# A change to a kernel

A Trainium2 kernel in raw Bass for eight cores. Each change is traced through the code before it is run; then its result is given, and at the end why.

## The inputs

From the reference program:

~~~python
kernel_name = 'mk_seq_postln_d1_jaxref_4096_177d2c'
~~~

The reference program's inputs, by name, type and shape, before any split over the cores:

~~~text
L0_attn_hidden_states: float32 [8, 2048, 4096]
L0_attn_in_proj_w: float32 [10304, 4096]
L0_attn_conv_weight: float32 [6144, 4]
L0_attn_conv_bias: float32 [6144]
L0_attn_dt_bias: float32 [64]
L0_attn_A_log: float32 [64]
L0_attn_D: float32 [64]
L0_attn_norm_weight: float32 [4096]
L0_attn_out_proj_w: float32 [4096, 4096]
L0_ffn_W_up: float32 [4096, 4096]
L0_ffn_gate_w: float32 [4, 4096]
L0_ffn_expert_bias: float32 [4]
L0_ffn_lora_A: float32 [4, 8, 4096]
L0_ffn_lora_B: float32 [4, 4096, 8]
~~~

## The kernel

This version passes the check below. Parts that the changes do not touch are left out, as marked.

~~~python
import contextlib
import numpy as np
import concourse.bass as bass
import concourse.mybir as mybir
from concourse.bass_utils import run_bass_kernel_spmd
F32 = mybir.dt.float32
BF16 = mybir.dt.bfloat16
AF = mybir.ActivationFunctionType
ALU = mybir.AluOpType
AX = mybir.AxisListType
O_BIG = 0
O_W = 131072
O_PH = 147456
O_HL = O_PH
O_TAB = O_PH + 4096
O_HBC = O_PH + 8192
O_XBC = O_PH + 14464
O_STATE = O_PH + 20608
O_SBF = O_PH + 22656
O_DTXS = O_PH + 24704
O_XTM = O_PH + 26752
O_YN = O_PH + 29312
O_YTMP = O_PH + 31360
O_YXD = O_PH + 35456
O_DM = O_PH + 39552
O_MW = O_PH + 43648
O_SCM = O_PH + 45696
O_SCG = O_PH + 49792
O_CACC = O_PH + 50304
O_EVAC = O_PH + 52352
O_STM = O_PH + 56448
O_C = O_PH + 58880
ARENA_F32 = 53184
class Steps:
    def __init__(self, sem, names):
        self.sem, self.names = sem, names.split()
    def at(self, n, name):
        return n * len(self.names) + self.names.index(name) + 1
    def all(self, n):
        return n * len(self.names)
class Seq:
    def __init__(self, sem):
        self.sem, self.n = sem, 0
    def inc(self, inst):
        inst.then_inc(self.sem, 1)
        self.n += 1
def build_mamba(L=2048):
    DM, II, CONV = 4096, 4096, 6144
    NCH = L // 128
    NBG = L // 256
    HP = L + 32
    GW = 8 * NCH
    TT = 512
    NT = L // TT
    nc = bass.Bass("TRN2", target_bir_lowering=False)
    stack = contextlib.ExitStack()
    def din(name, r, c):
        return nc.dram_tensor(name, [r, c], F32, kind="ExternalInput").ap().tensor
    def dint(name, r, c, dt):
        return nc.dram_tensor(name, [r, c], dt, kind="Internal").ap().tensor
# ... lines 61 to 84 left out
    out_fm = nc.dram_tensor("out_fm", [DM, L], F32, kind="ExternalOutput").ap().tensor
    def rows(t, w, r0, nr, c0, ncol):
        return bass.AP(t, r0 * w + c0, [[w, nr], [1, ncol]])
    ar32 = stack.enter_context(nc.sbuf_tensor("AR", [128, ARENA_F32], F32))
    ar16 = ar32.bitcast(BF16)
    PS = [stack.enter_context(nc.psum_tensor(f"PS{i}", [128, 512], F32)) for i in range(7)]
    PT = stack.enter_context(nc.psum_tensor("PT", [128, 512], F32))
    PB = PT.bitcast(BF16)
    PSA, PSB, PSC, PSD, PSE, PSF, PSG = PS
    def f32v(byte, n, p0=0, np_=128):
        return ar32[p0:p0 + np_, byte // 4:byte // 4 + n]
    def bfv(byte, n, p0=0, np_=128):
        return ar16[p0:p0 + np_, byte // 2:byte // 2 + n]
    def f32ap(byte, dims):
        return bass.AP(ar32, byte // 4, [[ARENA_F32, 128]] + dims)
    def bfap(byte, dims):
        return bass.AP(ar16, byte // 2, [[2 * ARENA_F32, 128]] + dims)
# ... lines 102 to 108 left out
    O_EB = O_C + 2368
# ... lines 110 to 117 left out
    O_NEGA, O_DTB, O_DREP = O_C + 3776, O_C + 4032, O_C + 4288
# ... lines 119 to 121 left out
    def xsl(tt, dc):
        return bfv(O_BIG + tt * 32768 + dc * 1024, 512)
    wbf = [bfv(O_W, 4096), bfv(O_W + 8192, 4096)]
    evac = [bfv(O_EVAC + 1024 * i, 512) for i in range(4)]
    O_T = [O_XBC + 4096 * i for i in range(8)]
# ... lines 127 to 132 left out
    def heads_rep(byte):
        return f32ap(byte, [[8, 8], [0, NCH], [1, 8]])
    def hl(c):
        return bfv(O_HL + c * 256, 128)
    def head_col(byte, h):
        return bass.AP(ar16, byte // 2 + h, [[2 * ARENA_F32, 128], [0, 128]])
    def tab_col(q, c, h):
        return f32v(O_TAB + (h // 8 % 2) * 16 * GW + (q * GW + c * 8 + h % 8) * 4, 1)
    def tab_rep(q, c, g):
        return f32ap(O_TAB + (g % 2) * 16 * GW + (q * GW + c * 8) * 4, [[1, 8], [0, 64]])
    def d_rep(g):
        return f32ap(O_DREP + g * 32, [[1, 8], [0, 64]])
    def hbcs(kb, cc, k, n=256):
        return bfv(O_HBC + kb % 2 * 3120 + (cc * 260 + k) * 2, n)
    def xbc(kb, cc, t0, n):
        return bfv(O_XBC + kb % 2 * 3072 + (cc * 256 + t0) * 2, n)
    state = f32v(O_STATE, 512)
    stm = f32v(O_STM, 512)
    sbf = [bfv(O_SBF + 1024 * i, 512) for i in range(2)]
    dtxs = [bfv(O_DTXS + 1024 * i, 512) for i in range(2)]
    xbtm = [bfv(O_XTM + 1280 * i, 640) for i in range(2)]
    xtm = [bfv(O_XTM + 1280 * i, 512) for i in range(2)]
    btm = [bfv(O_XTM + 1280 * i + 1024, 128) for i in range(2)]
    yn = [bfv(O_YN + 1024 * i, 512) for i in range(2)]
    ytmp = [f32v(O_YTMP + 2048 * i, 512) for i in range(2)]
    yxd = [f32v(O_YXD + 2048 * i, 512) for i in range(2)]
    dm_w = [f32v(O_DM + 2048 * i, 512) for i in range(2)]
    m_w = [bfv(O_MW + 1024 * i, 512) for i in range(2)]
    scm = [bfv(O_SCM + i * 256, 128) for i in range(16)]
    scg = [bfv(O_SCG + 256 * i, 128) for i in range(2)]
    cacc = [f32v(O_CACC + 1024 * i, 256) for i in range(2)]
    def ysl(tt, ic):
        return bfv(O_BIG + tt * 32768 + ic * 1024, 512)
    def zsl(oc):
        return f32v(O_BIG + oc * 2048, 512)
    o = O_PH
    xs = [f32v(o + 2048 * i, 512) for i in range(3)]
    rr = [f32v(o + 6144 + 2048 * i, 512) for i in range(3)]
    sq = [f32v(o + 12288 + 2048 * i, 512) for i in range(2)]
    acc1 = [f32v(o + 16384 + 2048 * i, 512) for i in range(2)]
    acc2 = [f32v(o + 20480 + 2048 * i, 512) for i in range(2)]
    mean = [f32v(o + 24576 + 2048 * i, 512) for i in range(2)]
    rstd = [f32v(o + 28672 + 2048 * i, 512) for i in range(2)]
    O_LR = o + 32768
    lr = [f32v(O_LR + 2048 * i, 512) for i in range(4)]
    gtile = [bfv(O_LR + 1024 * i, 512) for i in range(4)]
    ytile = [bfv(O_LR + 4096 + 1024 * i, 512) for i in range(4)]
    zb = bfv(O_LR + 8192, 512, 32, 32)
    O_LG = O_LR + 9216
    ohb = bfv(O_LG + 96, 16)
    bstT = bfv(O_LR + 9472, 4096, 32, 32)
    lgT = f32v(O_LR + 9472, 512, 0, 4)
    ohT = bfv(O_LR + 9472 + 2048, 512, 0, 4)
    zm = bfv(O_LR + 17664, 2048, 32, 32)
    O_AG = O_LR + 21760
    ag = bfv(O_AG, 2048)
    def sem(name):
        return stack.enter_context(nc.semaphore(name))
    d_cst, d_nw, d_cw, d_cb, d_zero = sem("d_cst"), sem("d_nw"), sem("d_cw"), sem("d_cb"), sem("d_zero")
    d_row = [sem(f"d_row{i}") for i in range(4)]
    d_x = [sem(f"d_x{i}") for i in range(NT)]
    d_wdt, d_tst = sem("d_wdt"), sem("d_tst")
    d_w = [sem(f"d_w{i}") for i in range(2)]
    d_ev = [sem(f"d_ev{i}") for i in range(4)]
    d_tab = [sem(f"d_tab{i}") for i in range(2)]
    d_hb = [sem(f"d_hb{i}") for i in range(2)]
    d_yn = [sem(f"d_yn{i}") for i in range(2)]
    d_gt = [sem(f"d_gt{i}") for i in range(4)]
    d_yt = [sem(f"d_yt{i}") for i in range(4)]
    d_pc, d_ag, d_bst = sem("d_pc"), sem("d_ag"), sem("d_bst")
    d_w2 = [sem(f"d_w2{i}") for i in range(2)]
    d_xs = [sem(f"d_xs{i}") for i in range(3)]
    d_rs = [sem(f"d_rs{i}") for i in range(3)]
    d_lr = [sem(f"d_lr{i}") for i in range(4)]
    d_lo = [sem(f"d_lo{i}") for i in range(4)]
    v_cst, p_cst, a_cst, g_cst = sem("v_cst"), sem("p_cst"), sem("a_cst"), sem("g_cst")
    p_mm, v_ev = sem("p_mm"), sem("v_ev")
    p_dt, a_dt = sem("p_dt"), sem("a_dt")
    VB = Steps(sem("v_tab"), "x one dtp a L S d ca")
    AB = Steps(sem("a_tab"), "abs exp ln eL eS ed")
    p_tab, p_lfm, v_hl, v_a2 = sem("p_tab"), sem("p_lfm"), sem("v_hl"), sem("v_a2")
    a_tap, v_conv, a_conv = sem("a_tap"), sem("v_conv"), sem("a_conv")
    PA = Steps(sem("p_a"), "tr m0 m1")
    VA = Steps(sem("v_a"), "min0 min1 scg scm0 scm1")
    AA = Steps(sem("a_a"), "xtm e0 e1")
    GA = Steps(sem("g_a"), "sbf dtxs")
    PY = Steps(sem("p_y"), "inter intra upd")
    VY = Steps(sem("v_y"), "eL y st")
    AY = Steps(sem("a_y"), "sq ln exp yr")
    GY = Steps(sem("g_y"), "xd stm yxd")
    v_seq = Seq(sem("v_seq"))
    VS_free = sem("v_ones")
    a_gt, v_gt = sem("a_gt"), sem("v_gt")
    p_g, v_r, v_acc, a_sq, g_acc = sem("p_g"), sem("v_r"), sem("v_acc"), sem("a_sq"), sem("g_acc")
    p_st, a_std = sem("p_st"), sem("a_std")
    VS = Steps(sem("v_st"), "mean sq var eps rstd")
    v_sub, g_h, v_h, a_h, g_ag = sem("v_sub"), sem("g_h"), sem("v_h"), sem("a_h"), sem("g_ag")
    PH = Steps(sem("p_head"), "z lgT ohT sel")
    VH = Steps(sem("v_head"), "lg zb lgt max oh ohT zm")
    NU = NCH * 8
    NKB = NBG * 8
    tiles = []
    gates = iter(range(32))
    for g in range(8):
        tiles += [("h", 32 + g), ("h", 40 + g)] + [("h", g * 4 + k) for k in range(4)]
        if g > 0:
            tiles += [("g", next(gates)) for _ in range(3 + (g == 7))]
    tiles += [("g", ic) for ic in gates]
    order = [(i, it) for it in range(NT) for i in (0, 1)] + [(i, it) for i in range(2, 80) for it in range(NT)]
    NM = len(order)
# ... lines 243 to 246 left out
    def ev_count(s, m):
        return (m - s) // 4 + 1
    t_first = 4.0 * (hbc_done[0] + 1)
    t_unit = [t_first + 14 + (4.0 * NM - t_first - 20) / NU * u for u in range(NU)]
# ... lines 251 to 259 left out
    for u, t in enumerate(t_unit):
# ... lines 261 to 265 left out
        if kb + 1 < NKB:
            steps += [(t + 3 + 1.0 * k, 1, ("conv", (kb + 1) * 6 + u % 2 * 3 + k)) for k in range(3)]
        if u % 2 == 0 and kb + 2 < NKB:
            steps.append((t + 0.5, 1, ("hb", kb + 2)))
        if c == 2 and g < 7:
            steps.append((t, 1, ("tab", g + 1)))
    steps = [x for _, _, x in sorted(steps, key=lambda x: x[:2])]
    HT = NT // 2
    group = []
    for mat, tts in ((0, range(HT)), (0, range(HT, NT)), (1, range(HT))) + tuple(
            (1, (tt,)) for tt in range(HT, NT)):
        for oc in range(32):
            for tt in tts:
                group.append((mat, oc, tt))
    NG = len(group)
    first = {}
    last_of = {}
    tile_of = []
    for G, (mat, oc, tt) in enumerate(group):
        t = (mat, oc, G // (32 * HT) if G < 96 * HT else 3 + (G - 96 * HT) // 32)
        n = first.setdefault(t, (len(first), G))[0]
        last_of[n] = G
        tile_of.append(n)
    first = {n: G for n, G in first.values()}
    NTILE = len(first)
    end_of = {(mat, tt): G for G, (mat, oc, tt) in enumerate(group) if oc == 31}
    stat_at = {(mat, tt): min(G + 1, NG - 1) for (mat, tt), G in end_of.items()}
    jobs_at = {G: [] for G in range(NG)}
    tail_jobs = []
    G, room = 0, 0.0
    for j in range(64 * NT):
        k, tt = j // (32 * NT), j // 32 % NT
        if k == 1 and tt == NT - 1:
            tail_jobs.append(j)
            continue
        if G < stat_at[k, tt] + 2:
            G, room = stat_at[k, tt] + 2, 0.0
        step = 0.8 if k == 0 else 0.5
        room += step
        jobs_at[G].append(j)
        if room >= 1.0:
            room -= 1.0
            G += 1
    done_at = {j: G for G in jobs_at for j in jobs_at[G]}
    head_at = {done_at[32 * tt + 31] + 3: tt for tt in range(NT)}
    def job(j):
        return j // (32 * NT), j // 32 % NT, j % 32
    block = stack.enter_context(nc.Block())
    def sync_prog(e):
        e.dma_start(cst, rows(cst_in, 512, 0, 128, 0, 512)).then_inc(d_cst, 16)
        for i, (t, n) in enumerate(csrc):
            e.dma_start(crow[i], rows(t, n, 0, 1, 0, n)).then_inc(d_row[i], 16)
        e.dma_start(nw_s, rows(nw_in, 32, 0, 128, 0, 32)).then_inc(d_nw, 16)
        e.dma_start(cw_s, rows(cw_in, 192, 0, 128, 0, 192)).then_inc(d_cw, 16)
        e.dma_start(cb_s, rows(cb_in, 48, 0, 128, 0, 48)).then_inc(d_cb, 16)
        e.wait_ge(g_cst, 1)
        e.dma_start(bass.AP(hbc_sp, 28, [[HP, 128], [128 * HP, 48], [1, 4]]),
                    bfap(O_HBC, [[4, 48], [1, 4]])).then_inc(d_zero, 16)
        for kind, *n in steps:
            if kind == "ev":
                m, = n
                i, it = order[m]
                k, t = tiles[i]
                e.wait_ge(v_ev, m + 1)
                dst = rows(hbc_sp, HP, t * 128, 128, 32 + it * TT, TT) if k == "h" else rows(
                    gate_sp, L, t * 128, 128, it * TT, TT)
                e.dma_start(dst, evac[m % 4]).then_inc(d_ev[m % 4], 16)
            elif kind == "T1":
                e.wait_ge(VB.sem, VB.at(0, "ca"))
                e.wait_ge(AB.sem, AB.at(0, "ed"))
                for q, t in enumerate((t_dtp, t_eL, t_eS, t_s1)):
                    e.dma_start(rows(tab_sp, 8 * GW, q * 128, 128, 0, 8 * GW), t).then_inc(d_tst, 16)
            elif kind == "tab":
                g, = n
                if g == 0:
                    e.wait_ge(d_tst, 64)
                elif g >= 2:
                    e.wait_ge(VY.sem, VY.at((g - 1) * NCH - 1, "st"))
                    e.wait_ge(GY.sem, GY.at((g - 1) * NCH - 1, "stm"))
                e.dma_start(f32ap(O_TAB + g % 2 * 16 * GW, [[GW, 4], [1, GW]]),
                            bass.AP(tab_sp, g * GW, [[8 * GW, 128], [128 * 8 * GW, 4], [1, GW]])).then_inc(
                                d_tab[g % 2], 16)
            elif kind == "hb":
                kb, = n
                g, t0 = kb // NBG, kb % NBG * 256 + 29
# ... lines 351 to 360 left out
                e.dma_start(bfap(O_HBC + kb % 2 * 3120 + 4 * 520, [[260, 2], [1, 259]]),
                            bass.AP(hbc_sp, (32 + g) * 128 * HP + t0, [[HP, 128], [1024 * HP, 2], [1, 259]])).then_inc(
                                d_hb[kb % 2], 16)
            elif kind == "yn":
                u, = n
                g, c = u // NCH, u % NCH
                e.wait_ge(AY.sem, AY.at(u, "yr"))
                e.dma_start(rows(yn_sp, II, c * 128, 128, g * 512, 512), yn[u % 2]).then_inc(d_yn[u % 2], 16)
        e.wait_ge(GY.sem, GY.all(NU))
        e.wait_ge(VY.sem, VY.all(NU))
# ... lines 371 to 378 left out
        def load_w(n):
            mat, oc, tt = group[first[n]]
            if n >= 2:
                e.wait_ge(p_g, last_of[n - 2] + 1)
            e.dma_start(wbf[n % 2], rows((wo_bf, wu_bf)[mat], DM, oc * 128, 128, 0, DM)).then_inc(d_w2[n % 2], 16)
        def load_gate(n):
            tt, ic = n // 32, n % 32
            s4 = n % 4
            if n >= 4:
                e.wait_ge(v_gt, n - 3)
            e.dma_start(gtile[s4], rows(gate_sp, L, ic * 128, 128, tt * TT, TT)).then_inc(d_gt[s4], 16)
            e.dma_start(ytile[s4], rows(yn_sp, II, tt * TT, TT, ic * 128, 128), transpose=True).then_inc(d_yt[s4], 16)
        def load_res(G):
            mat, oc, tt = group[G]
            if G >= 3:
                e.wait_ge(v_r, G - 2)
            if mat == 1:
                j = tt * 32 + oc
                e.wait_ge(d_lo[j % 4], 16 * (j // 4 + 1))
            e.dma_start(xs[G % 3], rows((xt, h1f_sp)[mat], L, oc * 128, 128, tt * TT, TT)).then_inc(d_xs[G % 3], 16)
        def load_ln(j):
            k, tt, ic = job(j)
            if j >= 4:
                e.wait_ge(d_lo[j % 4], 16 * (j // 4))
                if k == 0 or j < 32 * NT + 4:
                    e.wait_ge(a_h, min(j - 3, 32 * NT))
            else:
                e.wait_ge(v_gt, 32 * NT)
            G = gidx[k, ic, tt]
            e.wait_ge(d_rs[G % 3], 16 * (G // 3 + 1))
            e.dma_start(lr[j % 4], rows((r_sp, z_sp)[k], L, ic * 128, 128, tt * TT, TT)).then_inc(d_lr[j % 4], 16)
        gidx = {g: G for G, g in enumerate((m, o_, t) for m, o_, t in group)}
        load_w(0)
        for n in range(4):
            load_gate(n)
        load_w(1)
        for n in range(4, 32 * HT):
            load_gate(n)
        load_res(0)
        load_res(1)
        ngate = 32 * HT
        for G in range(NG):
            n = tile_of[G]
            if first[n] == G and 1 <= n < NTILE - 1:
                load_w(n + 1)
            if G + 2 < NG:
                load_res(G + 2)
            if ngate < 32 * NT:
                load_gate(ngate)
                ngate += 1
            if G + 1 < NG:
                for j in jobs_at[G + 1]:
                    load_ln(j)
        for s in range(4):
            e.wait_ge(d_lo[s], 16 * 16 * NT)
    def pe_prog(e):
        e.wait_ge(v_cst, 1)
        e.wait_ge(a_cst, 1)
        for i in range(4):
            e.wait_ge(d_row[i], 16)
            e.wait_ge(v_cst, 7 + i)
            n = csrc[i][1]
            e.matmul(PSG[0:128, 0:n], onesrow, crow[i], start=True, stop=True).then_inc(p_cst, 1)
        e.wait_ge(v_cst, 11)
        e.wait_ge(d_wdt, 16)
        for kind, *n in steps:
            if kind == "mm":
                m, r = n
                i, it = order[m]
                if r == 0:
                    if i == 0:
                        e.wait_ge(d_x[it], 16 * 32)
                        if it > 0:
# ... lines 452 to 462 left out
                for dc in range(8 * r, 8 * r + 8):
                    mm = e.matmul(ps[0:128, 0:TT], wbf[i % 2][:, dc * 128:(dc + 1) * 128], xsl(it, dc),
                                  start=(dc == 0), stop=(dc == 31))
                if r == 3:
                    mm.then_inc(p_mm, 1)
            elif kind == "T1":
                e.wait_ge(VB.sem, VB.at(0, "a"))
                e.wait_ge(a_dt, NT)
# ... lines 471 to 473 left out
                mm.then_inc(p_tab, 1)
            elif kind == "F":
                k, = n
                e.wait_ge(v_a2, k + 1)
# ... lines 478 to 480 left out
                mm.then_inc(p_lfm, 1)
            elif kind == "A":
                u, = n
                g, c = u // NCH, u % NCH
# ... lines 485 to 527 left out
        for G, (mat, oc, tt) in enumerate(group):
# ... lines 529 to 546 left out
            for mat_s, tt_s in stat_at:
                if stat_at[mat_s, tt_s] == G:
                    n = mat_s * NT + tt_s
                    e.wait_ge(v_acc, end_of[mat_s, tt_s] + 1)
                    e.wait_ge(g_acc, end_of[mat_s, tt_s] + 1)
                    if n > 0:
                        e.wait_ge(VS.sem, VS.at(n - 1, "var"))
                    e.matmul(PSE[0:128, 0:TT], ones128, acc1[tt_s % 2], start=True, stop=True)
                    e.matmul(PSF[0:128, 0:TT], ones128, acc2[tt_s % 2], start=True, stop=True).then_inc(p_st, 1)
            if G in head_at:
                t = head_at[G]
# ... lines 558 to 576 left out
            if G - 3 in head_at:
                t = head_at[G - 3]
                e.wait_ge(VH.sem, VH.at(t, "ohT"))
                e.matmul(PSG[32:64, 0:TT], selTb, ohT, start=True, stop=True).then_inc(PH.sem, 1)
    def act_prog(e):
        e.wait_ge(d_row[0], 16)
        e.activation(crow[0], crow[0], AF.Exp).then_inc(a_cst, 1)
        def tap(n):
            kb, cc = n // 6, n % 6
            g = kb // NBG
            t = g * 4 + cc if cc < 4 else (32, 40)[cc - 4] + g
            if cc == 0:
                e.wait_ge(d_hb[kb % 2], 32 * (kb // 2 + 1))
            if n >= 2:
                e.wait_ge(a_conv, n - 1)
            e.activation(cacc[n % 2], hbcs(kb, cc, 0), AF.Identity, scale=cw_s[:, t * 4:t * 4 + 1],
                         bias=cb_s[:, t:t + 1]).then_inc(a_tap, 1)
        for kind, *n in steps:
# ... lines 595 to 608 left out
                e.wait_ge(VB.sem, VB.at(0, "L"))
# ... lines 610 to 614 left out
            elif kind == "conv":
                n, = n
                if n == 0:
# ... lines 618 to 620 left out
                    e.wait_ge(g_cst, 2)
                if n % 6 == 0 and n >= 12:
                    e.wait_ge(PY.sem, PY.at(2 * (n // 6) - 3, "inter"))
                if n == 0 or n >= 6 and n % 3 == 0:
                    tap(n)
                if n < 5 or n >= 6 and n % 3 < 2:
                    tap(n + 1)
                e.wait_ge(v_conv, n + 1)
                e.activation(xbc(n // 6, n % 6, 0, 256), cacc[n % 2], AF.Silu).then_inc(a_conv, 1)
            elif kind == "A":
                u, = n
                r = u % 2
# ... lines 633 to 637 left out
                e.copy(xbtm[r], PB[:, 0:640]).then_inc(AA.sem, 1)
            elif kind == "B":
                u, = n
                for jb in range(2):
# ... lines 642 to 644 left out
                    e.activation(m_w[jb], dm_w[jb], AF.Exp).then_inc(AA.sem, 1)
            elif kind == "R":
                u, = n
                r = u % 2
# ... lines 649 to 653 left out
                e.activation(gcol2[r], gcol[r], AF.Ln, scale=1.0 / 512, bias=epsc).then_inc(AY.sem, 1)
                e.wait_ge(AY.sem, AY.at(u, "ln"))
                e.activation(gcol2[r], gcol2[r], AF.Exp, scale=-0.5).then_inc(AY.sem, 1)
                e.wait_ge(AY.sem, AY.at(u, "exp"))
                if u >= 2:
                    e.wait_ge(d_yn[r], 16 * (u // 2))
                e.activation(yn[r], yxd[r], AF.Identity, scale=gcol2[r]).then_inc(AY.sem, 1)
        def silu_gate(n):
            e.wait_ge(d_gt[n % 4], 16 * (n // 4 + 1))
            e.activation(gtile[n % 4], gtile[n % 4], AF.Silu).then_inc(a_gt, 1)
        def deviation(mat, tt):
            n = mat * NT + tt
            e.wait_ge(VS.sem, VS.at(n, "eps"))
            e.activation(rstd[n % 2], rstd[n % 2], AF.Sqrt).then_inc(a_std, 1)
        for n in range(32 * HT):
            silu_gate(n)
        ngate = 32 * HT
        for G, (mat, oc, tt) in enumerate(group):
            r = zsl(oc) if (mat, tt) == (1, NT - 1) else rr[G % 3]
            e.wait_ge(v_r, G + 1)
            if G >= 2:
                e.wait_ge(g_acc, G - 1)
            e.activation(sq[G % 2], r, AF.Square).then_inc(a_sq, 1)
            if (mat, tt) != (1, NT - 1):
                e.dma_start(rows((r_sp, z_sp)[mat], L, oc * 128, 128, tt * TT, TT), r).then_inc(d_rs[G % 3], 16)
            if ngate < 32 * NT:
                silu_gate(ngate)
                ngate += 1
            for mat_s, tt_s in stat_at:
                if stat_at[mat_s, tt_s] == G:
                    deviation(mat_s, tt_s)
            for j in jobs_at[G]:
                k, t, ic = job(j)
                e.wait_ge(g_h, j + 1)
                if k == 0:
                    e.dma_start(rows(h1f_sp, L, ic * 128, 128, t * TT, TT), lr[j % 4]).then_inc(d_lo[j % 4], 16)
                    e.activation(ysl(t, ic), lr[j % 4], AF.Copy).then_inc(a_h, 1)
                else:
                    e.dma_start(rows(out_fm, L, ic * 128, 128, t * TT, TT), lr[j % 4]).then_inc(d_lo[j % 4], 16)
        for j in tail_jobs:
            k, t, ic = job(j)
            if ic % 2 == 0:
                e.wait_ge(g_h, tail_jobs[0] + ic // 2 + 1)
            else:
                e.wait_ge(v_h, ic // 2 + 1)
            e.dma_start(rows(out_fm, L, ic * 128, 128, t * TT, TT), zsl(ic)).then_inc(d_lo[j % 4], 16)
    def dve_prog(e):
        e.wait_ge(d_cst, 16)
        e.tensor_copy(id128b, cst[:, 128:256]).then_inc(v_cst, 1)
        for p in (0, 64):
            e.tensor_copy(bfv(O_ID2, 64, p, 64), cst[p:p + 64, 128 + p:192 + p]).then_inc(v_cst, 1)
            e.tensor_scalar(bfv(O_NID2, 64, p, 64), cst[p:p + 64, 128 + p:192 + p], -1.0, None,
                            ALU.mult).then_inc(v_cst, 1)
        e.tensor_copy(selTb, selTf).then_inc(v_cst, 1)
        e.wait_ge(a_cst, 1)
        e.tensor_scalar(crow[0], crow[0], -1.0, None, ALU.mult).then_inc(v_cst, 1)
        for i in range(4):
            e.wait_ge(p_cst, i + 1)
            e.tensor_copy(crep[i], PSG[:, 0:csrc[i][1]]).then_inc(v_cst, 1)
        for kind, *n in steps:
            if kind == "ev":
                m, = n
                e.wait_ge(p_mm, m + 1)
                if m >= 4:
                    e.wait_ge(d_ev[m % 4], 16 * (m // 4))
                e.tensor_copy(evac[m % 4], (PSE, PSG)[m % 2][:, 0:TT]).then_inc(v_ev, 1)
            elif kind == "T0":
                e.wait_ge(a_dt, NT)
                e.wait_ge(v_cst, 11)
# ... lines 723 to 732 left out
                e.tensor_tensor(f32ap(O_T[4], [[GW, 8], [8, NCH], [1, 8]]), f32ap(O_T[3], [[GW, 8], [8, NCH], [1, 8]]),
                                heads_rep(O_NEGA), ALU.mult).then_inc(VB.sem, 1)
            elif kind == "T1":
                e.wait_ge(p_tab, 1)
                for t, ps in ((t_L, (PSA, PSB)), (t_S, (PSC, PSD))):
# ... lines 738 to 744 left out
                e.wait_ge(v_seq.sem, v_seq.n)
                e.tensor_tensor(t_S, t_S, t_L, ALU.subtract).then_inc(VB.sem, 1)
                e.wait_ge(AB.sem, AB.at(0, "ed"))
                e.tensor_tensor(t_s1, t_S, t_dtp, ALU.mult).then_inc(VB.sem, 1)
            elif kind == "E":
                k, = n
                if k == 0:
                    e.wait_ge(VB.sem, VB.at(0, "a"))
                else:
                    e.wait_ge(v_hl, k)
                v_seq.inc(e.tensor_copy(f32ap(O_A2, [[128, 4], [8, 8], [1, 8]]),
# ... lines 756 to 759 left out
            elif kind == "F":
# ... lines 761 to 764 left out
                e.tensor_tensor(bfv(O_HL + k * 1024, 512, 64, 64), PSF[64:128, 0:512],
                                bfv(O_HL + k * 1024, 512, 64, 64), ALU.subtract).then_inc(v_hl, 1)
            elif kind == "conv":
                n, = n
# ... lines 769 to 794 left out
            elif kind == "B" or kind == "C":
                u, = n
                g, c, r = u // NCH, u % NCH, u % 2
                if kind == "B":
                    e.wait_ge(AA.sem, AA.at(u, "xtm"))
                    if u >= 2:
                        e.wait_ge(VA.sem, VA.at(u - 2, "scm1"))
                    e.tensor_tensor(scg[r], PT[:, 320:448], triu, ALU.mult).then_inc(VA.sem, 1)
                    e.wait_ge(VA.sem, VA.at(u, "scg"))
                    if c == 0:
                        e.wait_ge(d_tab[g % 2], 16 * (g // 2 + 1))
                    if u >= 2:
                        e.wait_ge(PY.sem, PY.at(u - 2, "intra"))
                jb = 0 if kind == "B" else 1
                e.wait_ge(AA.sem, AA.at(u, f"e{jb}"))
                for j4 in range(4):
                    j = jb * 4 + j4
                    last = e.scalar_tensor_tensor(scm[r * 8 + j], scg[r], tab_col(0, c, g * 8 + j),
                                                  m_w[jb][:, j4 * 128:(j4 + 1) * 128], ALU.mult, ALU.mult)
                last.then_inc(VA.sem, 1)
            elif kind == "Z":
                u, = n
                g, c, r = u // NCH, u % NCH, u % 2
                e.wait_ge(PY.sem, PY.at(u, "inter"))
                if u >= 2:
                    e.wait_ge(AY.sem, AY.at(u - 2, "sq"))
                e.tensor_tensor(ytmp[r], PSB[:, 0:512], tab_rep(1, c, g), ALU.mult).then_inc(VY.sem, 1)
                e.wait_ge(PY.sem, PY.at(u, "intra"))
                e.wait_ge(VY.sem, VY.at(u, "eL"))
                e.tensor_tensor(ytmp[r], PSA[:, 0:512], ytmp[r], ALU.add).then_inc(VY.sem, 1)
            elif kind == "S":
                u, = n
                e.wait_ge(PY.sem, PY.at(u, "upd"))
# ... lines 828 to 834 left out
        e.wait_ge(GY.sem, GY.all(NU))
        e.tensor_scalar(ones128, ones128, 1.0 / 4096, None, ALU.mult).then_inc(VS_free, 1)
        def gate_mul(n):
            e.wait_ge(d_yt[n % 4], 16 * (n // 4 + 1))
            e.wait_ge(a_gt, n + 1)
            e.scalar_tensor_tensor(ysl(n // 32, n % 32), gtile[n % 4], nw_s[:, n % 32:n % 32 + 1], ytile[n % 4],
                                   ALU.mult, ALU.mult).then_inc(v_gt, 1)
        def statistics(mat, tt):
            n = mat * NT + tt
            m, r = mean[n % 2], rstd[n % 2]
            e.wait_ge(p_st, n + 1)
            if n >= 2:
                e.wait_ge(v_sub, 32 * (n - 1))
                e.wait_ge(g_h, 32 * (n - 1))
            e.tensor_copy(m, PSE[:, 0:TT]).then_inc(VS.sem, 1)
            e.wait_ge(VS.sem, VS.at(n, "mean"))
            e.tensor_tensor(r, m, m, ALU.mult).then_inc(VS.sem, 1)
            e.wait_ge(VS.sem, VS.at(n, "sq"))
            e.tensor_tensor(r, PSF[:, 0:TT], r, ALU.subtract).then_inc(VS.sem, 1)
            e.wait_ge(VS.sem, VS.at(n, "var"))
            e.tensor_scalar(r, r, 1e-5, None, ALU.add).then_inc(VS.sem, 1)
            e.wait_ge(a_std, n + 1)
            e.reciprocal(r, r).then_inc(VS.sem, 1)
        e.wait_ge(d_nw, 16)
        for n in range(32 * HT):
            gate_mul(n)
        ngate = 32 * HT
        for G, (mat, oc, tt) in enumerate(group):
            r = zsl(oc) if (mat, tt) == (1, NT - 1) else rr[G % 3]
            e.wait_ge(p_g, G + 1)
            e.wait_ge(d_xs[G % 3], 16 * (G // 3 + 1))
            if (mat, tt) != (1, NT - 1) and G >= 3:
                e.wait_ge(d_rs[G % 3], 16 * (G // 3))
                e.wait_ge(a_sq, G - 2)
                e.wait_ge(v_acc, G - 2)
            e.tensor_tensor(r, PS[G % 4][:, 0:TT], xs[G % 3], ALU.add).then_inc(v_r, 1)
            e.wait_ge(v_r, G + 1)
            if G > 0:
                e.wait_ge(v_acc, G)
            if oc == 0:
                n = mat * NT + tt
                if n >= 2:
                    e.wait_ge(p_st, n - 1)
                e.tensor_copy(acc1[tt % 2], r).then_inc(v_acc, 1)
            else:
                e.tensor_tensor(acc1[tt % 2], acc1[tt % 2], r, ALU.add).then_inc(v_acc, 1)
            if ngate < 32 * NT:
                gate_mul(ngate)
                ngate += 1
            for mat_s, tt_s in stat_at:
                if stat_at[mat_s, tt_s] == G:
                    statistics(mat_s, tt_s)
            for j in jobs_at[G]:
                k, t, ic = job(j)
                n = k * NT + t
                e.wait_ge(d_lr[j % 4], 16 * (j // 4 + 1))
                e.wait_ge(VS.sem, VS.at(n, "rstd"))
                e.tensor_tensor(lr[j % 4], lr[j % 4], mean[n % 2], ALU.subtract).then_inc(v_sub, 1)
            if G in head_at:
                t = head_at[G]
                e.wait_ge(PH.sem, PH.at(t, "z"))
                e.tensor_copy(lgT, PSG[0:4, 0:TT]).then_inc(VH.sem, 1)
                e.tensor_copy(zb, PSG[32:64, 0:TT]).then_inc(VH.sem, 1)
            if G - 1 in head_at:
                t = head_at[G - 1]
                e.wait_ge(PH.sem, PH.at(t, "lgT"))
                e.tensor_tensor(f32ap(O_LG, [[4, 4], [1, 4]]),
                                bass.AP(PSG, 0, [[512, 128], [4, 4], [1, 4]]),
                                f32ap(O_EB, [[0, 4], [1, 4]]), ALU.add).then_inc(VH.sem, 1)
                e.wait_ge(VH.sem, VH.at(t, "lgt"))
                e.tensor_reduce(f32v(O_LG + 64, 4), f32ap(O_LG, [[4, 4], [1, 4]]), AX.X, ALU.max).then_inc(VH.sem, 1)
                e.wait_ge(VH.sem, VH.at(t, "max"))
                e.tensor_tensor(bfap(O_LG + 96, [[4, 4], [1, 4]]), f32ap(O_LG, [[4, 4], [1, 4]]),
                                f32ap(O_LG + 64, [[1, 4], [0, 4]]), ALU.is_ge).then_inc(VH.sem, 1)
            if G - 2 in head_at:
                t = head_at[G - 2]
                e.wait_ge(PH.sem, PH.at(t, "ohT"))
                e.tensor_copy(ohT, PB[0:4, 0:TT]).then_inc(VH.sem, 1)
            if G - 3 in head_at:
                t = head_at[G - 3]
                e.wait_ge(PH.sem, PH.at(t, "sel"))
                e.tensor_tensor(zm[:, t * TT:(t + 1) * TT], PSG[32:64, 0:TT], zb, ALU.mult).then_inc(VH.sem, 1)
        n = 2 * NT - 1
        e.wait_ge(VS.sem, VS.at(n, "rstd"))
        for j in tail_jobs:
            k, t, ic = job(j)
            e.wait_ge(a_sq, end_of[1, t] - 31 + ic + 1)
            e.tensor_tensor(zsl(ic), zsl(ic), mean[n % 2], ALU.subtract).then_inc(v_sub, 1)
            if ic % 2 == 1:
                e.wait_ge(v_sub, j + 1)
                e.tensor_tensor(zsl(ic), zsl(ic), rstd[n % 2], ALU.mult).then_inc(v_h, 1)
    def pool_prog(e):
        def load_tile(i):
            k, t = tiles[i]
            e.dma_start(wbf[i % 2], rows(win_t, DM, (t + 32 * (k == "h")) * 128, 128, 0, DM)).then_inc(d_w[i % 2], 16)
        e.dma_start(bfap(O_T[0], [[64, 32], [1, 64]]),
                    bass.AP(win_t, 80 * 128 * DM, [[DM, 128], [128, 32], [1, 64]])).then_inc(d_wdt, 16)
        for it in range(NT):
            for dc in range(32):
                e.dma_start(xsl(it, dc), rows(xt, L, dc * 128, 128, it * TT, TT)).then_inc(d_x[it], 16)
            if it == 0:
                e.memset(zero, 0.0).then_inc(g_cst, 1)
                e.memset(epsc, 1e-5).then_inc(g_cst, 1)
                load_tile(0)
                load_tile(1)
        for kind, *n in steps:
            if kind == "w":
                i, = n
                e.wait_ge(p_mm, m_last[i - 2] + 1)
                load_tile(i)
                if 8 <= i < 72:
                    n = i - 8
                    e.dma_start(rows((wo_bf, wu_bf)[n // 32], DM, (n % 32) * 128, 128, 0, DM),
                                rows((wout_t, wup_t)[n // 32], DM, (n % 32) * 128, 128, 0, DM)).then_inc(d_pc, 16)
            elif kind == "A":
                u, = n
                g, c, r = u // NCH, u % NCH, u % 2
# ... lines 952 to 955 left out
                if c == 0:
                    e.memset(sbf[r], 0.0).then_inc(GA.sem, 1)
                    e.wait_ge(d_tab[g % 2], 16 * (g // 2 + 1))
                else:
                    e.wait_ge(VY.sem, VY.at(u - 1, "st"))
                    e.tensor_copy(sbf[r], state).then_inc(GA.sem, 1)
            elif kind == "B":
                u, = n
                g, c, r = u // NCH, u % NCH, u % 2
                e.wait_ge(AA.sem, AA.at(u, "xtm"))
                if u >= 2:
                    e.wait_ge(PY.sem, PY.at(u - 2, "upd"))
                e.tensor_tensor(dtxs[r], xtm[r], tab_rep(3, c, g), ALU.mult).then_inc(GA.sem, 1)
            elif kind == "X":
                u, = n
                g, c, r = u // NCH, u % NCH, u % 2
                if u >= 2:
                    e.wait_ge(AY.sem, AY.at(u - 2, "yr"))
                e.tensor_tensor(yxd[r], xtm[r], d_rep(g), ALU.mult).then_inc(GY.sem, 1)
                if u > 0:
                    e.wait_ge(VY.sem, VY.at(u - 1, "st"))
                if c == 0:
                    e.memset(stm, 0.0).then_inc(GY.sem, 1)
                else:
                    e.tensor_tensor(stm, state, tab_rep(2, c, g), ALU.mult).then_inc(GY.sem, 1)
            elif kind == "S":
                u, = n
                r = u % 2
# ... lines 984 to 992 left out
        e.memset(ag, 0.0).then_inc(g_ag, 1)
        e.dma_start(bstT, rows(loraB_st, DM, 0, 32, 0, DM)).then_inc(d_bst, 16)
        e.wait_ge(g_ag, 1)
        e.dma_start(bfap(O_AG, [[64, 32], [1, 4]]),
                    bass.AP(gwT, 0, [[4, 128], [128 * 4, 32], [1, 4]])).then_inc(d_ag, 16)
        e.dma_start(bfap(O_AG + 64, [[64, 32], [1, 32]]),
                    bass.AP(loraA_T, 0, [[32, 128], [128 * 32, 32], [1, 32]])).then_inc(d_ag, 16)
        for G, (mat, oc, tt) in enumerate(group):
            e.wait_ge(a_sq, G + 1)
            if G > 0:
                e.wait_ge(g_acc, G)
            if oc == 0:
                n = mat * NT + tt
                if n >= 2:
                    e.wait_ge(p_st, n - 1)
                e.tensor_copy(acc2[tt % 2], sq[G % 2]).then_inc(g_acc, 1)
            else:
                e.tensor_tensor(acc2[tt % 2], acc2[tt % 2], sq[G % 2], ALU.add).then_inc(g_acc, 1)
            for j in jobs_at[G]:
                k, t, ic = job(j)
                e.wait_ge(v_sub, j + 1)
                e.tensor_tensor(lr[j % 4], lr[j % 4], rstd[(k * NT + t) % 2], ALU.mult).then_inc(g_h, 1)
        for j in tail_jobs[::2]:
            k, t, ic = job(j)
            e.wait_ge(v_sub, j + 1)
            e.tensor_tensor(zsl(ic), zsl(ic), rstd[(2 * NT - 1) % 2], ALU.mult).then_inc(g_h, 1)
    block.tensor(pe_prog)
    block.vector(dve_prog)
    block.scalar(act_prog)
    block.gpsimd(pool_prog)
    block.sync(sync_prog)
    stack.close()
    return nc
def tile_w(wT, ntile):
    wT = np.asarray(wT, np.float32)
    out_dim = wT.shape[1]
    pad = ntile * 128 - out_dim
    if pad:
        wT = np.concatenate([wT, np.zeros((wT.shape[0], pad), np.float32)], axis=1)
    r = wT.reshape(32, 128, ntile, 128).transpose(2, 1, 0, 3)
    return np.ascontiguousarray(r.reshape(ntile * 128, 4096))
def make_consts():
    consts = np.zeros((128, 512), np.float32)
    ii, jj = np.arange(128)[:, None], np.arange(128)[None, :]
    consts[:, 0:128] = (ii <= jj)
    consts[:, 128:256] = np.eye(128)
    consts[0:64, 256:320] = np.eye(64)
    for e in range(4):
        consts[e, 320 + 8 * e:320 + 8 * e + 8] = 1.0
    consts[:, 352:480] = 1.0
    return consts
def kernel(**inp):
    a = {k: np.asarray(v, dtype=np.float32) for k, v in inp.items()}
    x = a["L0_attn_hidden_states"]
    B, L, DM = x.shape
# ... lines 1048 to 1068 left out
    res = run_bass_kernel_spmd(nc, in_maps, core_ids=list(range(B)))
    out = np.stack([np.ascontiguousarray(res.results[b]["out_fm"]).T for b in range(B)])
    return np.ascontiguousarray(out, dtype=np.float32)
~~~

## The check

Each version is built for the chip and then run in the instruction-level simulator with its race detector on. The run must end, and the outputs must be finite and agree with the reference within bounds. A version can fail by a data race, a semaphore race, a deadlock, NaN or inf, wrong values, a read of memory that it has not written, or a refusal by the build. The simulator fills memory that was never written with NaN and refuses most reads of bytes that still belong to an earlier tile. The race detector takes semaphore waits and drains, with what follows from them, as order. Queue order serves between TensorE's matmuls and transposes, except in the row-tile case below; on another engine it does not order a compute instruction's write after an earlier compute instruction's read, whatever the distance. It also counts as data races, when nothing orders them, two engines on one PSUM bank and 32-partition quadrant, reads included; two matmuls from different row tiles of one tiling mode into one bank and quadrant; and two Pool instructions in which different Q7 cores both read or both write the same 16 partitions, the cores being counted from each operand's start partition. A wait on an engine's compute instruction covers its earlier compute instructions. Most reads of SBUF or PSUM bytes last written under another tensor's name are refused, padding included.

## Change 1, to the kernel above

~~~diff
--- before.py
+++ after.py
@@ -163,8 +163,9 @@
     cacc = [f32v(O_CACC + 1024 * i, 256) for i in range(2)]
     def ysl(tt, ic):
         return bfv(O_BIG + tt * 32768 + ic * 1024, 512)
-    def zsl(oc):
-        return f32v(O_BIG + oc * 2048, 512)
+    def zsl(tt, oc):
+        slot = oc if tt < NT - 1 else 32 + oc if oc < 16 else oc - 16
+        return f32v(O_BIG + slot * 2048, 512)
     o = O_PH
     xs = [f32v(o + 2048 * i, 512) for i in range(3)]
     rr = [f32v(o + 6144 + 2048 * i, 512) for i in range(3)]
@@ -205,6 +206,7 @@
     d_rs = [sem(f"d_rs{i}") for i in range(3)]
     d_lr = [sem(f"d_lr{i}") for i in range(4)]
     d_lo = [sem(f"d_lo{i}") for i in range(4)]
+    d_zo = [sem(f"d_zo{i}") for i in range(16)]
     v_cst, p_cst, a_cst, g_cst = sem("v_cst"), sem("p_cst"), sem("a_cst"), sem("g_cst")
     p_mm, v_ev = sem("p_mm"), sem("v_ev")
     p_dt, a_dt = sem("p_dt"), sem("a_dt")
@@ -300,7 +302,7 @@
             continue
         if G < stat_at[k, tt] + 2:
             G, room = stat_at[k, tt] + 2, 0.0
-        step = 0.8 if k == 0 else 0.5
+        step = 0.8 if k == 0 else 2 / 3 if tt < HT else 0.5
         room += step
         jobs_at[G].append(j)
         if room >= 1.0:
@@ -310,6 +312,14 @@
     head_at = {done_at[32 * tt + 31] + 3: tt for tt in range(NT)}
     def job(j):
         return j // (32 * NT), j // 32 % NT, j % 32
+    def stays(mat, tt):
+        return mat == 1 and tt >= HT
+    def out_sem(j):
+        k, tt, ic = job(j)
+        return d_zo[ic] if stays(k, tt) and tt < NT - 1 and ic < 16 else d_lo[j % 4]
+    def lnt(j):
+        k, tt, ic = job(j)
+        return zsl(tt, ic) if stays(k, tt) else lr[j % 4]
     block = stack.enter_context(nc.Block())
     def sync_prog(e):
         e.dma_start(cst, rows(cst_in, 512, 0, 128, 0, 512)).then_inc(d_cst, 16)
@@ -428,9 +438,12 @@
                 ngate += 1
             if G + 1 < NG:
                 for j in jobs_at[G + 1]:
-                    load_ln(j)
+                    if not stays(*job(j)[:2]):
+                        load_ln(j)
         for s in range(4):
-            e.wait_ge(d_lo[s], 16 * 16 * NT)
+            e.wait_ge(d_lo[s], 16 * (16 * NT - 4))
+        for s in range(16):
+            e.wait_ge(d_zo[s], 16)
     def pe_prog(e):
         e.wait_ge(v_cst, 1)
         e.wait_ge(a_cst, 1)
@@ -669,12 +682,12 @@
             silu_gate(n)
         ngate = 32 * HT
         for G, (mat, oc, tt) in enumerate(group):
-            r = zsl(oc) if (mat, tt) == (1, NT - 1) else rr[G % 3]
+            r = zsl(tt, oc) if stays(mat, tt) else rr[G % 3]
             e.wait_ge(v_r, G + 1)
             if G >= 2:
                 e.wait_ge(g_acc, G - 1)
             e.activation(sq[G % 2], r, AF.Square).then_inc(a_sq, 1)
-            if (mat, tt) != (1, NT - 1):
+            if not stays(mat, tt):
                 e.dma_start(rows((r_sp, z_sp)[mat], L, oc * 128, 128, tt * TT, TT), r).then_inc(d_rs[G % 3], 16)
             if ngate < 32 * NT:
                 silu_gate(ngate)
@@ -689,14 +702,14 @@
                     e.dma_start(rows(h1f_sp, L, ic * 128, 128, t * TT, TT), lr[j % 4]).then_inc(d_lo[j % 4], 16)
                     e.activation(ysl(t, ic), lr[j % 4], AF.Copy).then_inc(a_h, 1)
                 else:
-                    e.dma_start(rows(out_fm, L, ic * 128, 128, t * TT, TT), lr[j % 4]).then_inc(d_lo[j % 4], 16)
+                    e.dma_start(rows(out_fm, L, ic * 128, 128, t * TT, TT), lnt(j)).then_inc(out_sem(j), 16)
         for j in tail_jobs:
             k, t, ic = job(j)
             if ic % 2 == 0:
                 e.wait_ge(g_h, tail_jobs[0] + ic // 2 + 1)
             else:
                 e.wait_ge(v_h, ic // 2 + 1)
-            e.dma_start(rows(out_fm, L, ic * 128, 128, t * TT, TT), zsl(ic)).then_inc(d_lo[j % 4], 16)
+            e.dma_start(rows(out_fm, L, ic * 128, 128, t * TT, TT), zsl(t, ic)).then_inc(d_lo[j % 4], 16)
     def dve_prog(e):
         e.wait_ge(d_cst, 16)
         e.tensor_copy(id128b, cst[:, 128:256]).then_inc(v_cst, 1)
@@ -860,10 +873,12 @@
             gate_mul(n)
         ngate = 32 * HT
         for G, (mat, oc, tt) in enumerate(group):
-            r = zsl(oc) if (mat, tt) == (1, NT - 1) else rr[G % 3]
+            r = zsl(tt, oc) if stays(mat, tt) else rr[G % 3]
             e.wait_ge(p_g, G + 1)
             e.wait_ge(d_xs[G % 3], 16 * (G // 3 + 1))
-            if (mat, tt) != (1, NT - 1) and G >= 3:
+            if (mat, tt) == (1, NT - 1) and oc >= 16:
+                e.wait_ge(d_zo[oc - 16], 16)
+            elif not stays(mat, tt) and G >= 3:
                 e.wait_ge(d_rs[G % 3], 16 * (G // 3))
                 e.wait_ge(a_sq, G - 2)
                 e.wait_ge(v_acc, G - 2)
@@ -887,9 +902,12 @@
             for j in jobs_at[G]:
                 k, t, ic = job(j)
                 n = k * NT + t
-                e.wait_ge(d_lr[j % 4], 16 * (j // 4 + 1))
+                if stays(k, t):
+                    e.wait_ge(a_sq, end_of[k, t] + 1)
+                else:
+                    e.wait_ge(d_lr[j % 4], 16 * (j // 4 + 1))
                 e.wait_ge(VS.sem, VS.at(n, "rstd"))
-                e.tensor_tensor(lr[j % 4], lr[j % 4], mean[n % 2], ALU.subtract).then_inc(v_sub, 1)
+                e.tensor_tensor(lnt(j), lnt(j), mean[n % 2], ALU.subtract).then_inc(v_sub, 1)
             if G in head_at:
                 t = head_at[G]
                 e.wait_ge(PH.sem, PH.at(t, "z"))
@@ -919,10 +937,10 @@
         for j in tail_jobs:
             k, t, ic = job(j)
             e.wait_ge(a_sq, end_of[1, t] - 31 + ic + 1)
-            e.tensor_tensor(zsl(ic), zsl(ic), mean[n % 2], ALU.subtract).then_inc(v_sub, 1)
+            e.tensor_tensor(zsl(t, ic), zsl(t, ic), mean[n % 2], ALU.subtract).then_inc(v_sub, 1)
             if ic % 2 == 1:
                 e.wait_ge(v_sub, j + 1)
-                e.tensor_tensor(zsl(ic), zsl(ic), rstd[n % 2], ALU.mult).then_inc(v_h, 1)
+                e.tensor_tensor(zsl(t, ic), zsl(t, ic), rstd[n % 2], ALU.mult).then_inc(v_h, 1)
     def pool_prog(e):
         def load_tile(i):
             k, t = tiles[i]
@@ -1011,11 +1029,11 @@
             for j in jobs_at[G]:
                 k, t, ic = job(j)
                 e.wait_ge(v_sub, j + 1)
-                e.tensor_tensor(lr[j % 4], lr[j % 4], rstd[(k * NT + t) % 2], ALU.mult).then_inc(g_h, 1)
+                e.tensor_tensor(lnt(j), lnt(j), rstd[(k * NT + t) % 2], ALU.mult).then_inc(g_h, 1)
         for j in tail_jobs[::2]:
             k, t, ic = job(j)
             e.wait_ge(v_sub, j + 1)
-            e.tensor_tensor(zsl(ic), zsl(ic), rstd[(2 * NT - 1) % 2], ALU.mult).then_inc(g_h, 1)
+            e.tensor_tensor(zsl(t, ic), zsl(t, ic), rstd[(2 * NT - 1) % 2], ALU.mult).then_inc(g_h, 1)
     block.tensor(pe_prog)
     block.vector(dve_prog)
     block.scalar(act_prog)
~~~

### Trace

1. The hunks in order, without judgement.
- `zsl(tt, oc)`: slots of 2048 bytes in the big region, `oc` for tt<3, `32+oc` or `oc-16` for tt=3.
- `d_zo`: 16 new semaphores.
- `step`: 2/3 for k=1, tt<2.
- `stays`, `out_sem`, `lnt`: mat 1 with tt 2 or 3 stays in SBUF.
- sync: `load_ln` is skipped for those jobs; the final counts become `16 * (16 * NT - 4)` on `d_lo` and 16 on each `d_zo`.
- ACT: Square source, `d_rs` store condition, output source and semaphore.
- DVE: `r`, the waits before the residual add, the wait before the job's subtract, the tail tiles.
- Pool: `lnt(j)` and tail tiles.

2. Numbers. L=2048 gives NT=4, HT=2, NG=256. Groups 0–63 are mat 0 tt 0/1, 64–127 mat 0 tt 2/3, 128–191 mat 1 tt 0/1, 192–223 mat 1 tt 2, 224–255 mat 1 tt 3. `end_of`: (1,0)=190, (1,1)=191, (1,2)=223, (1,3)=255. `stat_at`: 191, 192, 224, 255.

3. Are slots 0–31 free when (1,2) writes them? They are bytes 0–65535, that is `ysl(0,·)` and `ysl(1,·)`, last read as moving operand by groups 128–191. The head matmuls may read them also. Jobs of mat 0 tt 2 start at 129 and 64 jobs at 0.8 end near 180, so the last head is near 183 and its last part near 186, under 192. DVE at G=192 does `e.wait_ge(p_g, G + 1)`, i.e. 193. The Trainium skill's page on TensorE says matmuls complete in program order, so every earlier PE read is finished. The ACT writes of `ysl` came before the PE reads through `a_h`; PE's own wait is in left-out lines that the change does not touch.

4. Slots 32–47 for (1,3), oc<16: bytes 65536–98303 are `ysl(2,·)`, read last at G=223. DVE at G=224 waits for `p_g` 225. Meanwhile PE in groups 224–255 reads `ysl(3,·)`, bytes 98304–131071, slots 48–63, which no `zsl` reaches. Disjoint.

5. Slots 0–15 for (1,3), oc≥16 reuse tile (1,2). The job schedule decides whether `e.wait_ge(d_zo[oc - 16], 16)` can be met. Jobs of (1,0) start at G=193 with room 0. The first: 0.667, then 1.333 → G=194 with room 0.333, then 0.333+0.667, which in floating point falls just short of 1 (0.9999…), so the next job also lands there and carries to 1.667. The rhythm stays two advances for three jobs, so 64 jobs make 42 advances, with room near 0.667, giving G=235. The tests against 194 and 226 do not reset it. Job ic=0 of (1,2) is at 235, ic=1,2 at 236, ic=15 and 16 at 243, ic=31 at 251. Even a slip of one group is harmless: all lie under 256, so no `jobs_at` key is missing.

6. Deadlock over `d_zo`? DVE at G=240 waits for job ic=0, whose subtract DVE issued in iteration 235. At G=255 it waits for ic=15, subtracted in iteration 243. The Pool product needs `v_sub` and `a_sq` of that same iteration, and the ACT store needs `g_h`. ACT at iteration 235 needs `v_r` 236, Pool needs `a_sq` 236. SP must have loaded jobs up to j=191, the last at SP iteration about 234, with `load_res(236)` waiting for `v_r` 234. None needs DVE iteration 240. The middle trip G=248 wants ic=8, issued at 239. No cycle.

7. Data order on that reuse. The store's `d_zo` increment comes after Pool's multiply (`g_h`), after DVE's subtract (`v_sub`), after `e.wait_ge(a_sq, end_of[k, t] + 1)`. A full 16 means that the store has finished reading. Each `d_zo` has one store, so no second DMA can fill its count.

8. The in-place subtract on (1,2) must follow DVE's own earlier read for `acc1`, which queue order does not give. The job waits for `VS.at(6, "rstd")`; that chain begins with `p_st` 7, and PE issued it after `v_acc >= 224`. Thus all 32 accumulations are complete. The tile's write is before it by `v_r`. ACT's Square reads are covered by `a_sq` 224. The same chain serves the tail with n=7.

9. Does slowing (1,0) and (1,1) to 2/3 upset `mean`/`rstd` reuse? `statistics(1,2)`, n=6, runs at DVE G=224 and waits for `v_sub` and `g_h` 160. Job 159 sits at about G=213 or 214, earlier on DVE and Pool alike. n=7 at G=255 waits for 192; job 191 is at 235. The jobs of n=5 between 214 and 235 use index 1 while n=6 writes index 0. Satisfied.

10. The removed waits for `stays`: `d_rs`, `a_sq`, `v_acc` guarded `rr[G % 3]`, which groups from 192 on no longer write. `d_rs` now ends with G=191; `load_ln` for j≤191 uses `gidx` below 192, so `16 * (G // 3 + 1)` is reachable. `xs` stays guarded by `v_r`, and `sq` by `g_acc`.

11. `d_lo` counts. 256 jobs, 64 per semaphore, less 16 jobs on `d_zo`, four from each residue: 60 = `16 * NT - 4`. `load_ln` up to j=191 waits for `16 * (j // 4)`, whose jobs are all on `d_lo`. Could jobs 208 and up fill such a wait early? ACT issues them after jobs 188–191, whose subtracts needed `d_lr`, hence after SP had passed those waits. `load_res` waits only concern j<128, met earlier still by the `lr` chain. The final wait takes the whole total.

12. SP per trip: at most two `load_ln` per group for tt 0/1, so job j−4 is always in an earlier iteration than j. `v_sub` and `g_h` still rise in job order: 0–223, then the tail with `tail_jobs[0]` = 224.

13. Legality: the operands are fp32 SBUF views, 128 partitions from 0, no PSUM on Pool. Pool's in-place multiplies use the same cores for the same partitions, and `rstd` reaches Pool via `v_sub` after DVE's `rstd` wait. The semaphores come to about 114 of the 256 on the core, of which some are reserved. No bytes are added to the arena. No printed call keeps the old one-argument `zsl`; left-out lines cannot be checked.

14. Weighing: no fault was found. The riskiest new access is DVE's write of `zsl(3, 16..31)` over `zsl(2, 0..15)`, closed by `e.wait_ge(d_zo[oc - 16], 16)` with jobs issued from 235 to 243, ahead of 240 to 255. The forecast is a pass, with the left-out PE lines as the remaining doubt.

Verdict before the run: it passes the check (chance of passing: 89 in 100).

### Result

The version passed the check. It also gave the right result on a Trainium2 chip.

## Why change 1 passed

A near version failed with a semaphore race:

~~~text
SemaphoreRace: DVE (I-36349) waits for semaphore $150 d_lo0 >= 784, which can be met by Activation (I-42665) (incremented it to 768), Activation (I-42682) (incremented it to 784) and also by Activation (I-42696) (incremented it to 800), Activation (I-42710) (incremented it to 816): on hardware the wait may pass after either.
~~~

From that version to this one:

~~~diff
--- before.py
+++ after.py
@@ -207,4 +207,5 @@
     d_lr = [sem(f"d_lr{i}") for i in range(4)]
     d_lo = [sem(f"d_lo{i}") for i in range(4)]
+    d_zo = [sem(f"d_zo{i}") for i in range(16)]
     v_cst, p_cst, a_cst, g_cst = sem("v_cst"), sem("p_cst"), sem("a_cst"), sem("g_cst")
     p_mm, v_ev = sem("p_mm"), sem("v_ev")
@@ -314,4 +315,7 @@
     def stays(mat, tt):
         return mat == 1 and tt >= HT
+    def out_sem(j):
+        k, tt, ic = job(j)
+        return d_zo[ic] if stays(k, tt) and tt < NT - 1 and ic < 16 else d_lo[j % 4]
     def lnt(j):
         k, tt, ic = job(j)
@@ -438,5 +442,7 @@
                         load_ln(j)
         for s in range(4):
-            e.wait_ge(d_lo[s], 16 * 16 * NT)
+            e.wait_ge(d_lo[s], 16 * (16 * NT - 4))
+        for s in range(16):
+            e.wait_ge(d_zo[s], 16)
     def pe_prog(e):
         e.wait_ge(v_cst, 1)
@@ -697,5 +703,5 @@
                     e.activation(ysl(t, ic), lr[j % 4], AF.Copy).then_inc(a_h, 1)
                 else:
-                    e.dma_start(rows(out_fm, L, ic * 128, 128, t * TT, TT), lnt(j)).then_inc(d_lo[j % 4], 16)
+                    e.dma_start(rows(out_fm, L, ic * 128, 128, t * TT, TT), lnt(j)).then_inc(out_sem(j), 16)
         for j in tail_jobs:
             k, t, ic = job(j)
@@ -872,6 +878,5 @@
             e.wait_ge(d_xs[G % 3], 16 * (G // 3 + 1))
             if (mat, tt) == (1, NT - 1) and oc >= 16:
-                j = (2 * NT - 2) * 32 + oc - 16
-                e.wait_ge(d_lo[j % 4], 16 * (j // 4 + 1))
+                e.wait_ge(d_zo[oc - 16], 16)
             elif not stays(mat, tt) and G >= 3:
                 e.wait_ge(d_rs[G % 3], 16 * (G // 3))
~~~

The easiest place to break is the reuse of slots 0 to 15: tile 3 writes `zsl(3, 16..31)` over `zsl(2, 0..15)` while output stores may still read them. The line that keeps it right is `e.wait_ge(d_zo[oc - 16], 16)`. `out_sem(j)` gives each `d_zo` exactly one store, so only that store can meet the wait.

The near version waited on `d_lo[j % 4]` with `j = (2 * NT - 2) * 32 + oc - 16`. At group 240, j is 192, hence `d_lo0 >= 784`. Job 192 takes the semaphore to 784, job 188 to 768, and jobs 196 and 200 to 800 and 816. DVE subtracts 196 in group 237 and 200 in group 239, before the wait, so their stores may be in flight with that of 192. Job 204 comes in group 241, after the wait, which fits the four increments named.

The deciding rule is in the message and in the Trainium skill's page on DMA: a store adds its 16 in separate steps as its engines finish, so with several stores in flight on one semaphore a count short of their whole total does not show that a particular one has landed.

The trace in hindsight. Step 7 decided it ("Each `d_zo` has one store"), with step 5's schedule and step 6's deadlock test behind it. Recounted, job ic=0 falls in group 235, ic=15 in 243 and ic=31 in 251, as stated.

Two false details, both harmless. Step 9: "job 191 is at 235"; after 41 advances from 193 it is at 234, so the jobs of n=5 end at 234. Step 6: "the last at SP iteration about 234"; SP loads `jobs_at[G + 1]`, so it is 233.

Step 3 (PE's own wait) and step 13 (unseen calls of `zsl`) rested on left-out lines; the pass settles both for the check.

To carry over. When a buffer's reuse is made to wait for one particular DMA store, check that each later store on the same semaphore that the wait does not count is ordered after that wait or after the increments that the wait counts. If one that the wait does not count is ordered after neither, its count on the shared semaphore does not identify the store, whereas a semaphore with a single store does.
